# Vision transformer layer with attention and a mixture-of-experts feed-forward

A Trainium2 kernel in raw Bass, and a series of changes to it. Each change is traced through the code, then its result is given.

The kernel embeds 64 images as 2304 tokens in 18 tiles of 128 rows, normalises and projects them, runs attention in 32 steps of two images, and sends the tokens through expert feed-forward networks, first tile by tile and then in 26 packed groups. Five engine programs run side by side; `two_by_two` gives each but sync a software pipeline in which every stage works on an older tile by its lag, with a start and an end written out around a `Fori` that handles two tiles per trip. Buffers come mostly in pairs chosen by tile parity, `VE` holds the variances for the reciprocal square roots that gpsimd computes, and `ARENA` is shared by the first phase and the later ones. Ordering between engines is by semaphores: a producer counts with `then_inc` when it finishes, and a consumer, or the engine that will overwrite the buffer, mostly waits for tile number plus an offset.

## The inputs

The reference program's inputs, by name, type and shape:

~~~text
x: float32 [64, 3, 96, 96]
L0_tok_conv_w: float32 [192, 3, 16, 16]
L0_tok_conv_b: float32 [192]
L0_tok_pos_table: float32 [1024, 192]
L0_attn_Wq: float32 [192, 192]
L0_attn_Wk: float32 [192, 192]
L0_attn_bk: float32 [192]
L0_attn_Wv: float32 [192, 192]
L0_attn_bv: float32 [192]
L0_attn_gq: float32 [192]
L0_attn_gk: float32 [192]
L0_attn_Wo: float32 [192, 192]
L0_attn_bo: float32 [192]
L0_ffn_Ws: float32 [192, 9]
L0_ffn_bs: float32 [9]
L0_ffn_W1: float32 [9, 192, 768]
L0_ffn_b1: float32 [9, 768]
L0_ffn_W2: float32 [9, 768, 192]
L0_ffn_b2: float32 [9, 192]
~~~

## The kernel

This version passes the check below. Parts that the changes do not touch are left out, as marked.

~~~python
from contextlib import ExitStack
import concourse.bass as bass
from concourse import mybir
F32 = mybir.dt.float32
I32 = mybir.dt.int32
ALU = mybir.AluOpType
ACT = mybir.ActivationFunctionType
AX = mybir.AxisListType
P = 128
IMAGES, CHANNELS, SIDE = 64, 3, 96
PATCH = 16
GRID = SIDE // PATCH
SEQ = GRID * GRID
TOKENS = IMAGES * SEQ
TILES = TOKENS // P
D = 192
DB = D - P
PIXELS = CHANNELS * PATCH * PATCH
KC = PIXELS // P
HEADS, HD = 12, 16
HEADS_A = P // HD
PAIRS = HEADS // 2
DFF = 768
FC = DFF // P
FH = DFF // 2
EXPERTS = 9
EPS = 1e-5
GROUPS = (TOKENS + EXPERTS * (P - 1)) // P
STEP_IMAGES = 2
STEPS = IMAGES // STEP_IMAGES
STEP_TOKENS = STEP_IMAGES * SEQ
K2 = 2 * SEQ
TE = TILES * EXPERTS
POS_TABLE_SIDE = 32
CONSTS = {}
_at = 0
for _name, _n in (("ident", P), ("before", P), ("ones", P), ("first", EXPERTS), ("thresholds", TILES),
                  ("groups", GROUPS), ("keep", TE), ("heads_a", HEADS_A), ("heads_b", HEADS - HEADS_A),
                  ("parity", 2)):
    CONSTS[_name] = (_at, _at + _n)
    _at += _n
NCONST = _at
def tile_at(i, k):
    return 2 * i + k, k % 2, i + k // 2
def vit_kernel(nc, patches, conv_w, conv_b, pos, w_qkv, w_o, gq, gk, w_router, w1, w1_rest, w2, b2, consts, out):
    packed = nc.dram_tensor("packed_tokens", (GROUPS * P, D), F32, kind="Internal").ap()
    packed_y = nc.dram_tensor("packed_outputs", (GROUPS * P, D), F32, kind="Internal").ap()
    v_dram = nc.dram_tensor("v_rows", (TOKENS, D), F32, kind="Internal").ap()
    v_by_image = v_dram.rearrange("(n k) d -> k n d", k=SEQ)
    with ExitStack() as ctx:
        def sb(name, cols, dt=F32):
            return ctx.enter_context(nc.sbuf_tensor(name, [P, cols], dt))
        def sem(name):
            return ctx.enter_context(nc.semaphore(name))
        bank = [ctx.enter_context(nc.psum_tensor(f"bank{i}", [P, 512], F32)) for i in range(8)]
# ... lines 56 to 59 left out
        H = sb("H", TILES * D)
        QK = sb("QK", 4 * TOKENS)
        CST = sb("CST", NCONST)
        WO = sb("WO", 2 * D)
        WR = sb("WR", 2 * EXPERTS)
        NEGHALF = sb("NEGHALF", 2)
        LOG = sb("LOG", TE)
        KEEP1 = sb("KEEP1", TILES)
        SHARE = sb("SHARE", TILES)
        SLOT = sb("SLOT", TILES, I32)
        GROUP_EXPERT = sb("GROUP_EXPERT", GROUPS, I32)
        def const(name, rows=P):
            a, b = CONSTS[name]
            return CST[0:rows, a:b]
        ARENA = sb("ARENA", 5800)
        marks = [0]
        def cut(n):
            a = marks[0]
            marks[0] += n
            assert marks[0] <= 5800
            return ARENA[:, a:a + n]
        PT = [cut(KC * P) for _ in range(2)]
        CW = cut(KC * D)
        WQKV = [cut(3 * D) for _ in range(2)]
        XN = [cut(D) for _ in range(2)]
        QKN = [cut(2 * D) for _ in range(2)]
        VST = [cut(D) for _ in range(2)]
        marks[0] = 0
        HS = cut(DFF)
        HT = cut(DFF)
        XR = [cut(D) for _ in range(2)]
        YR = [cut(D) for _ in range(2)]
        OR = [cut(2 * P) for _ in range(2)]
        GR = [cut(D) for _ in range(4)]
        OUTR = [cut(D) for _ in range(4)]
        RT = cut(8 * TE)
        XT = [sb(f"XT{i}", 2 * P) for i in range(2)]
        KR = [sb(f"KR{i}", STEP_IMAGES * HEADS * SEQ) for i in range(2)]
        SB = [sb(f"SB{i}", STEP_IMAGES * PAIRS * SEQ) for i in range(2)]
        PR = [sb(f"PR{i}", STEP_IMAGES * PAIRS * SEQ) for i in range(2)]
        V2 = [sb(f"V2{i}", STEP_IMAGES * D) for i in range(2)]
        VS = [sb(f"VS{i}", STEP_IMAGES * D) for i in range(2)]
        NP2 = STEP_IMAGES * PAIRS
        MX = sb("MX", NP2)
        SM = sb("SM", NP2)
        RC = sb("RC", NP2)
        R2 = sb("R2", 2 * NP2)
        GAIN = sb("GAIN", 4)
        GM = sb("GM", HEADS)
        STH = sb("STH", 6)
        STQK = sb("STQK", 12)
        MVH = [sb(f"MVH{i}", 2) for i in range(2)]
        MVQK = [sb(f"MVQK{i}", 4) for i in range(2)]
        RSH = [sb(f"RSH{i}", 1) for i in range(2)]
        RSQK = [sb(f"RSQK{i}", 2) for i in range(2)]
        VE = sb("VE", 3)
        CB = sb("CB", D)
        SMALL = sb("SMALL", 16 * TILES)
        SMALLE = sb("SMALLE", 8 * EXPERTS)
        GCMP = sb("GCMP", GROUPS * EXPERTS)
        QA, QB = QK[:, 0:TOKENS], QK[:, TOKENS:2 * TOKENS]
        KA, KB = QK[:, 2 * TOKENS:3 * TOKENS], QK[:, 3 * TOKENS:4 * TOKENS]
        XN2 = QK[:, 2 * TOKENS:2 * TOKENS + TILES * D]
        COMMON = QK[:, 0:2 * TOKENS].rearrange("p (g n) -> p g n", g=2)
# ... lines 124 to 129 left out
        gains_ready = sem("gains_ready")
        set_up = sem("set_up")
        h_set = sem("h_set")
        conv_done = sem("conv_done")
        h_added = sem("h_added")
        h_stats = sem("h_stats")
        h_aggr = sem("h_aggr")
        h_rstd = sem("h_rstd")
        xn_ready = sem("xn_ready")
        h_plus_xn = sem("h_plus_xn")
        xt_transposed = sem("xt_transposed")
        xt_copied = sem("xt_copied")
        qk_done = sem("qk_done")
        v_done = sem("v_done")
        v_copied = sem("v_copied")
        v_stored = [sem(f"v_stored{i}") for i in range(2)]
        qk_stats = sem("qk_stats")
        qk_aggr = sem("qk_aggr")
        qk_rstd = sem("qk_rstd")
        qk_normed = sem("qk_normed")
        qkT_done = sem("qkT_done")
        qkT_copied = sem("qkT_copied")
        waited = sem("waited")
        ve_h = sem("ve_h")
        ve_qk = sem("ve_qk")
        kr_ready = sem("kr_ready")
        scores_done = sem("scores_done")
        max_ready = sem("max_ready")
        s_shifted = sem("s_shifted")
        exp_done = sem("exp_done")
        denom = sem("denom")
        v2_in = [sem(f"v2_in{i}") for i in range(2)]
        vs_ready = sem("vs_ready")
        pv_done = sem("pv_done")
        o_copied = sem("o_copied")
# ... lines 165 to 168 left out
        h2_aggr = sem("h2_aggr")
        h2_rstd = sem("h2_rstd")
        xn2_ready = sem("xn2_ready")
        xn2_saved = sem("xn2_saved")
# ... lines 173 to 186 left out
        ranks_done = sem("ranks_done")
        slots_ready = sem("slots_ready")
        groups_ready = sem("groups_ready")
        zeroed = sem("zeroed")
        packed_zeroed = sem("packed_zeroed")
        scattered = sem("scattered")
        xr_in = [sem(f"xr_in{i}") for i in range(2)]
        y_stored = [sem(f"y_stored{i}") for i in range(2)]
        gathered = [sem(f"gathered{i}") for i in range(4)]
        mixed = sem("mixed")
        out_stored = [sem(f"out_stored{i}") for i in range(4)]
        block = ctx.enter_context(nc.Block())
        def ride(e):
            e.sem_inc(waited, 1)
        def two_by_two(e, step, lags, tiles):
            last = max(lags)
            first = last + 2 + (tiles - last) % 2
            for s in range(first):
                step(0, [s - lag if s >= lag else None for lag in lags])
            with e.Fori(0, (tiles - first) // 2) as i:
                for u in range(2):
                    step(i, [first + u - lag for lag in lags])
            for s in range(tiles, tiles + last):
                step(0, [s - lag if s - lag < tiles else None for lag in lags])
        @block.sync
        def _(sp):
            sp.dma_start(PT[0], patches[0]).then_inc(patch_in[0], 16)
            sp.dma_start(CW, conv_w).then_inc(patch_w_in, 16)
            sp.dma_start(PT[1], patches[1]).then_inc(patch_in[1], 16)
            sp.dma_start(H[:], pos).then_inc(pos_in, 16)
            sp.dma_start(CB[:], conv_b).then_inc(pos_in, 16)
            sp.dma_start(CST[:], consts).then_inc(consts_in, 16)
            sp.dma_start(WQKV[0], w_qkv[0:P]).then_inc(patch_w_in, 16)
            sp.dma_start(WQKV[1][0:DB + 1], w_qkv[P:D + 1]).then_inc(patch_w_in, 16)
            for row, g in enumerate((gq, gk)):
                sp.dma_start(GAIN[:, row:row + 1], g[0:P]).then_inc(mixer_w_in, 16)
                sp.dma_start(GAIN[0:DB, 2 + row:3 + row], g[P:D]).then_inc(mixer_w_in, 16)
            def patch_step(i, ks):
                if ks[0] is not None:
                    t, par, half = tile_at(i, ks[0])
                    sp.wait_ge(conv_done, t - 1)
                    sp.dma_start(PT[par], patches[bass.ds(t, 1)].rearrange("a p n -> (a p) n")).then_inc(patch_in[par], 16)
                t, par, half = tile_at(i, ks[1])
                sp.wait_ge(v_copied, t + 1)
                sp.dma_start(v_dram[bass.ds(t * P, P)], VST[par]).then_inc(v_stored[par], 16)
            with sp.Fori(0, (TILES - 2) // 2) as i:
                for u in range(2):
                    patch_step(i, [2 + u, u])
            for u in range(2):
                patch_step(0, [None, TILES - 2 + u])
            for dst, src in ((WO[:, 0:D], w_o[0:P]), (WO[0:DB + 1, D:2 * D], w_o[P:D + 1]),
                             (WR[:, 0:EXPERTS], w_router[0:P]), (WR[0:DB + 1, EXPERTS:2 * EXPERTS], w_router[P:D + 1])):
                sp.dma_start(dst, src).then_inc(mixer_w_in, 16)
            for par in range(2):
                sp.wait_ge(v_stored[par], 16 * TILES // 2)
            def v2_load(a, par):
                for copy in range(2):
                    sp.dma_start(V2[par][copy * SEQ:copy * SEQ + SEQ, :].rearrange("p (n d) -> p n d", n=STEP_IMAGES),
                                 v_by_image[:, bass.ds(a * STEP_IMAGES, STEP_IMAGES), :]).then_inc(v2_in[par], 16)
            for a in range(2):
                v2_load(a, a)
            with sp.Fori(0, (STEPS - 2) // 2) as i:
                for u in range(2):
                    a = 2 * i + 2 + u
                    sp.wait_ge(vs_ready, a - 1)
                    v2_load(a, u)
            sp.wait_ge(scattered, 16 * TILES)
            for r in range(2):
                sp.dma_start(XR[r], packed[r * P:r * P + P]).then_inc(xr_in[r], 16)
            with sp.Fori(0, (GROUPS - 2) // 2) as i:
                for u in range(2):
                    sp.wait_ge(ffn_t_done, TILES + 2 * i + u + 1)
                    sp.dma_start(XR[u], packed[bass.ds((2 * i + u + 2) * P, P)]).then_inc(xr_in[u], 16)
                    sp.wait_ge(y_used, TILES + 2 * i + u + 1)
                    sp.dma_start(packed_y[bass.ds((2 * i + u) * P, P)], YR[u]).then_inc(y_stored[u], 16)
            for r in range(GROUPS - 2, GROUPS):
                sp.wait_ge(y_used, TILES + r + 1)
                sp.dma_start(packed_y[r * P:r * P + P], YR[r % 2]).then_inc(y_stored[r % 2], 16)
            for t in range(TILES):
                sp.wait_ge(mixed, t + 1)
                sp.dma_start(out[t * P:t * P + P], OUTR[t % 4]).then_inc(out_stored[t % 4], 16)
            for ring in range(4):
                sp.wait_ge(out_stored[ring], 16 * len(range(ring, TILES, 4)))
        @block.tensor
        def _(pe):
            ident = const("ident")
            def conv(i, k):
# ... lines 274 to 277 left out
                for c in range(KC):
                    last = pe.matmul(bank[par][:, 0:D], PT[par][:, c * P:c * P + P], CW[:, c * D:c * D + D],
                                     start=c == 0, stop=c == KC - 1)
                last.then_inc(conv_done, 1)
            def transpose_tile(src, dst):
                pe.transpose(dst[:, 0:P], src[:, 0:P], ident)
                return pe.transpose(dst[0:DB, P:2 * P], src[:, P:D], ident)
            def transpose_xn(i, k):
                t, par, half = tile_at(i, k)
                pe.wait_ge(xn_ready, t + 1)
                if k >= 1:
                    pe.wait_ge(xt_copied, t)
                transpose_tile(XN[par], bank[2]).then_inc(xt_transposed, 1)
            def project(i, k):
                t, par, half = tile_at(i, k)
                pe.wait_ge(xt_copied, t + 1)
                if k >= 2:
                    pe.wait_ge(qk_normed, t - 1)
                x = XT[par]
                pe.matmul(bank[3 + par][:, 0:2 * D], x[:, 0:P], WQKV[0][:, 0:2 * D], start=True, stop=False)
                pe.matmul(bank[3 + par][:, 0:2 * D], x[0:DB + 1, P:2 * P], WQKV[1][0:DB + 1, 0:2 * D], start=False, stop=True).then_inc(qk_done, 1)
                if k >= 1:
                    pe.wait_ge(v_copied, t)
                pe.matmul(bank[5][:, 0:D], x[:, 0:P], WQKV[0][:, 2 * D:3 * D], start=True, stop=False)
                pe.matmul(bank[5][:, 0:D], x[0:DB + 1, P:2 * P], WQKV[1][0:DB + 1, 2 * D:3 * D], start=False, stop=True).then_inc(v_done, 1)
            def transpose_qk(i, k):
                t, par, half = tile_at(i, k)
# ... lines 305 to 309 left out
                for j in range(2):
                    last = pe.transpose(bank[6][0:DB, (2 + j) * P:(3 + j) * P], n[:, j * D + P:j * D + D], ident)
                last.then_inc(qkT_done, 1)
            def patch_step(i, ks):
                for stage, k in zip((conv, transpose_qk, project, transpose_xn), ks):
                    if k is not None:
                        stage(i, k)
            pe.sem_inc(qkT_done, 2)
            pe.wait_ge(consts_in, 16)
            pe.wait_ge(patch_w_in, 48)
            pe.wait_ge(set_up, 2)
            two_by_two(pe, patch_step, (0, 4, 2, 1), TILES)
            def scores(i, k):
# ... lines 323 to 326 left out
                ka = KR[par][:, 0:STEP_IMAGES * HEADS_A * SEQ]
                kb = KR[par][0:DB, STEP_IMAGES * HEADS_A * SEQ:]
                for n in range(STEP_IMAGES):
                    for j in range(PAIRS):
# ... lines 331 to 333 left out
                        else:
                            at = n * (HEADS - HEADS_A) * SEQ + (j - HEADS_A // 2) * K2
                            keys, queries = kb[:, at:at + K2], QB[0:DB, bass.ds(a * STEP_TOKENS + n * SEQ, SEQ)]
                        o = (n * PAIRS + j) * SEQ
                        last = pe.matmul(bank[par][0:K2, o:o + SEQ], keys, queries, start=True, stop=True)
                last.then_inc(scores_done, 1)
            def weigh_v(i, k):
                a, par, half = tile_at(i, k)
                pe.wait_ge(vs_ready, a + 1)
                pe.wait_ge(o_copied, a + 1)
                for n in range(STEP_IMAGES):
                    for j in range(PAIRS):
# ... lines 346 to 348 left out
                        last = pe.matmul(bank[2 + par][row:row + 32, col:col + SEQ], VS[par][0:K2, at * 32:at * 32 + 32],
                                         PR[par][0:K2, at * SEQ:at * SEQ + SEQ], start=True, stop=True)
                last.then_inc(pv_done, 1)
            def attention_step(i, ks):
                for stage, k in zip((scores, weigh_v), ks):
                    if k is not None:
                        stage(i, k)
# ... lines 356 to 359 left out
            def project_o(i, k):
# ... lines 361 to 365 left out
                pe.matmul(bank[0][:, 0:D], o[:, 0:P], WO[:, 0:D], start=True, stop=False)
                pe.matmul(bank[0][:, 0:D], o[0:DB + 1, P:2 * P], WO[0:DB + 1, D:2 * D], start=False, stop=True).then_inc(w_done, 1)
            def ffn_transpose(n, par, guard):
                if guard:
                    pe.wait_ge(ffn_xt, n)
                transpose_tile(XR[par], bank[1]).then_inc(ffn_t_done, 1)
# ... lines 372 to 380 left out
            def ffn_turn(n, guard):
                if guard:
                    pe.wait_ge(ht_copied, n)
                for g in range(2):
                    pe.wait_ge(gelu_done, 2 * n + 1 + g)
                    for c in range(FC // 2):
                        last = pe.transpose(bank[4 + g][:, c * P:c * P + P], HS[:, g * FH + c * P:g * FH + c * P + P], ident)
                    last.then_inc(ht_done, 1)
            def ffn_down(n, expert, guard):
                pe.wait_ge(ht_copied, n + 1)
                if guard:
                    pe.wait_ge(y_used, n)
                for c in range(FC):
                    last = pe.matmul(bank[6][:, 0:D], HT[:, c * P:c * P + P], W2[:, bass.ds((expert * FC + c) * D, D)],
                                     start=c == 0, stop=c == FC - 1)
                last.then_inc(y_done, 1)
            def route(t, par, guard):
                if guard:
                    pe.wait_ge(log_copied, t)
                x = XT[par]
                pe.matmul(bank[7][:, 0:EXPERTS], x[:, 0:P], WR[:, 0:EXPERTS], start=True, stop=False)
                pe.matmul(bank[7][:, 0:EXPERTS], x[0:DB + 1, P:2 * P], WR[0:DB + 1, EXPERTS:2 * EXPERTS],
                          start=False, stop=True).then_inc(router_done, 1)
            def mixer_step(i, ks):
                kw, kt, kf, kh = ks
                if kh is not None:
                    ffn_turn(tile_at(i, kh)[0], kh >= 1)
                if kf is not None:
                    t, par, half = tile_at(i, kf)
                    ffn_up(t, par, 0, kf >= 1)
                    route(t, par, kf >= 1)
                if kw is not None:
                    project_o(i, kw)
                if kh is not None:
                    ffn_down(tile_at(i, kh)[0], 0, kh >= 1)
                if kt is not None:
                    t, par, half = tile_at(i, kt)
                    pe.wait_ge(xn2_ready, t + 1)
                    ffn_transpose(t, par, kt >= 1)
# ... lines 420 to 448 left out
        def _(act):
            def load_experts():
                act.dma_start(W1A[:], w1).then_inc(expert_w_in, 16)
                act.dma_start(W1B[0:DB + 1, :], w1_rest).then_inc(expert_w_in, 16)
                act.dma_start(W2[:], w2).then_inc(expert_w_in, 16)
                act.dma_start(B2[:], b2).then_inc(expert_w_in, 16)
            def copy_xt(src, par):
                act.activation(XT[par][:, 0:P], src[:, 0:P], ACT.Copy)
                return act.activation(XT[par][0:DB, P:2 * P], src[0:DB, P:2 * P], ACT.Copy)
            def patch_step(i, ks):
                kx, kv, kq = ks
                if kx is not None:
                    t, par, half = tile_at(i, kx)
                    act.wait_ge(xt_transposed, t + 1)
                    if kx >= 2:
                        act.wait_ge(v_done, t - 1)
                    copy_xt(bank[2], par).then_inc(xt_copied, 1)
                if kv is not None:
                    t, par, half = tile_at(i, kv)
                    act.wait_ge(v_done, t + 1)
                    if kv >= 2:
                        act.wait_ge(v_stored[par], 16 * half)
                    act.activation(VST[par], bank[5][:, 0:D], ACT.Copy).then_inc(v_copied, 1)
                if kq is not None:
                    t, par, half = tile_at(i, kq)
                    act.wait_ge(qkT_done, t + 3)
                    qk = QK[:, :].rearrange("p (j g n) -> p j g n", j=2, g=2)
                    act.activation(qk[:, :, 0, bass.ds(t * P, P)],
                                   bank[6][:, 0:2 * P].rearrange("p (j n) -> p j n", j=2), ACT.Copy)
                    act.activation(qk[0:DB, :, 1, bass.ds(t * P, P)],
                                   bank[6][0:DB, 2 * P:4 * P].rearrange("p (j n) -> p j n", j=2), ACT.Copy).then_inc(qkT_copied, 1)
            act.sem_inc(qkT_copied, 1)
            act.sem_inc(o_copied, 2)
            act.wait_ge(patch_w_in, 48)
            act.wait_ge(consts_in, 16)
            load_experts()
            two_by_two(act, patch_step, (1, 2, 4), TILES)
            def attention_step(i, ks):
                ke, ko = ks
                if ke is not None:
                    a, par, half = tile_at(i, ke)
                    act.wait_ge(s_shifted, a + 1)
                    if ke >= 2:
                        act.wait_ge(pv_done, a - 1)
                    act.activation(PR[par][0:K2, :], SB[par][0:K2, :], ACT.Exp, scale=HD ** -0.5).then_inc(exp_done, 1)
                if ko is not None:
                    a, par, half = tile_at(i, ko)
                    act.wait_ge(pv_done, a + 1)
                    act.activation(QA[:, bass.ds(a * STEP_TOKENS, STEP_TOKENS)], bank[2 + par][:, 0:STEP_TOKENS], ACT.Copy)
                    act.activation(QB[0:DB, bass.ds(a * STEP_TOKENS, STEP_TOKENS)],
                                   bank[2 + par][0:DB, STEP_TOKENS:2 * STEP_TOKENS], ACT.Copy).then_inc(o_copied, 1)
            two_by_two(act, attention_step, (0, 2), STEPS)
            def gelu(n, guard):
# ... lines 502 to 506 left out
            def mixer_step(i, ks):
                ko, kx, kg = ks
                if ko is not None:
                    t, par, half = tile_at(i, ko)
                    if ko >= 2:
                        act.wait_ge(w_done, t - 1)
                    act.activation(OR[par][:, 0:P], QA[:, bass.ds(t * P, P)], ACT.Copy)
                    act.activation(OR[par][0:DB, P:2 * P], QB[0:DB, bass.ds(t * P, P)], ACT.Copy).then_inc(or_ready, 1)
                if kg is not None:
                    gelu(tile_at(i, kg)[0], kg >= 1)
                if kx is not None:
                    t, par, half = tile_at(i, kx)
                    act.wait_ge(ffn_t_done, t + 1)
                    if kx >= 2:
                        act.wait_ge(router_done, t - 1)
                    copy_xt(bank[1], par).then_inc(ffn_xt, 1)
            act.wait_ge(o_copied, STEPS + 2)
            act.wait_ge(set_up, 4)
            two_by_two(act, mixer_step, (0, 1, 2), TILES)
            act.wait_ge(log_shifted, 1)
# ... lines 527 to 529 left out
                if kg is not None:
                    gelu(TILES + tile_at(i, kg)[0], True)
                if kx is not None:
                    n, par, half = tile_at(i, kx)
                    act.wait_ge(ffn_t_done, TILES + n + 1)
                    act.wait_ge(f1_done, 2 * (TILES + n - 1))
                    copy_xt(bank[1], par).then_inc(ffn_xt, 1)
            two_by_two(act, group_step, (0, 1), GROUPS)
        @block.vector
        def _(dve):
            def norm(dst, src, mv, rstd):
                return dve.tensor_scalar(dst, src, mv[:, 0:1], rstd, ALU.subtract, ALU.mult)
            for par in range(2):
                dve.memset(XT[par][DB:DB + 1, P:2 * P], 1.0).then_inc(set_up, 1)
            dve.wait_ge(consts_in, 16)
            dve.wait_ge(mixer_w_in, 64)
            dve.tensor_scalar(GM[:, 0:HEADS_A], const("heads_a"), GAIN[:, 0:1], GAIN[:, 1:2], ALU.mult, ALU.mult)
            dve.tensor_scalar(GM[0:DB, HEADS_A:HEADS], const("heads_b", DB), GAIN[0:DB, 2:3], GAIN[0:DB, 3:4],
                              ALU.mult, ALU.mult).then_inc(gains_ready, 1)
            dve.wait_ge(h_set, 1)
            def patch_step(i, ks):
                kh, kn, ks_, kq = ks
                if kn is not None:
                    t, par, half = tile_at(i, kn)
                    dve.wait_ge(h_rstd, t + 1)
                    if kn >= 2:
                        dve.wait_ge(xt_transposed, t - 1)
                        dve.wait_ge(h_plus_xn, t - 1)
                    norm(XN[par], H[:, bass.ds(t * D, D)], MVH[par], RSH[par][:, 0:1]).then_inc(xn_ready, 1)
                if kq is not None:
                    t, par, half = tile_at(i, kq)
                    dve.wait_ge(qk_rstd, t + 1)
                    dve.wait_ge(qkT_done, t + 1)
                    norm(QKN[par][:, 0:D], bank[3 + par][:, 0:D], MVQK[par][:, 0:2], RSQK[par][:, 0:1])
                    norm(QKN[par][:, D:2 * D], bank[3 + par][:, D:2 * D], MVQK[par][:, 2:4], RSQK[par][:, 1:2]).then_inc(qk_normed, 1)
                if kh is not None:
                    t, par, half = tile_at(i, kh)
                    dve.wait_ge(conv_done, t + 1)
                    h = H[:, bass.ds(t * D, D)]
                    dve.tensor_tensor(h, bank[par][:, 0:D], h, ALU.add).then_inc(h_added, 1)
                if ks_ is not None:
                    t, par, half = tile_at(i, ks_)
                    dve.wait_ge(qk_done, t + 1)
                    for j in range(2):
                        last = dve.bn_stats(STQK[:, 6 * j:6 * j + 6], bank[3 + par][:, j * D:j * D + D])
                    last.then_inc(qk_stats, 1)
                if kh is not None:
                    t, par, half = tile_at(i, kh)
                    dve.wait_ge(h_added, t + 1)
                    ride(dve)
                    dve.bn_stats(STH[:, :], H[:, bass.ds(t * D, D)]).then_inc(h_stats, 1)
                if ks_ is not None:
                    t, par, half = tile_at(i, ks_)
                    dve.wait_ge(qk_stats, t + 1)
                    ride(dve)
                    for j in range(2):
                        last = dve.bn_aggr(MVQK[par][:, 2 * j:2 * j + 2], STQK[:, 6 * j:6 * j + 6])
                    last.then_inc(qk_aggr, 1)
                if kh is not None:
                    t, par, half = tile_at(i, kh)
                    dve.wait_ge(h_stats, t + 1)
                    ride(dve)
                    dve.bn_aggr(MVH[par][:, :], STH[:, :]).then_inc(h_aggr, 1)
            two_by_two(dve, patch_step, (0, 1, 2, 4), TILES)
            def attention_step(i, ks):
                km, kd = ks
                if kd is not None:
                    a, par, half = tile_at(i, kd)
                    dve.wait_ge(exp_done, a + 1)
                    dve.reduce_sum(SM[0:K2, :], PR[par][0:K2, :].rearrange("p (m q) -> p m q", q=SEQ), axis=AX.X).then_inc(denom, 1)
                if km is not None:
                    a, par, half = tile_at(i, km)
                    dve.wait_ge(scores_done, a + 1)
                    dve.reduce_max(MX[0:K2, :], bank[par][0:K2, 0:NP2 * SEQ].rearrange("p (m q) -> p m q", q=SEQ), axis=AX.X).then_inc(max_ready, 1)
                if kd is not None:
                    dve.wait_ge(denom, 3 * tile_at(i, kd)[0] + 1)
                    dve.reciprocal(RC[0:K2, :], SM[0:K2, :]).then_inc(denom, 1)
                if km is not None:
                    a, par, half = tile_at(i, km)
                    dve.wait_ge(max_ready, a + 1)
                    dve.tensor_tensor(SB[par][0:K2, :].rearrange("p (m q) -> p m q", q=SEQ),
                                      bank[par][0:K2, 0:NP2 * SEQ].rearrange("p (m q) -> p m q", q=SEQ),
                                      MX[0:K2, :].unsqueeze(2).to_broadcast([K2, NP2, SEQ]), ALU.subtract).then_inc(s_shifted, 1)
                if kd is not None:
                    a, par, half = tile_at(i, kd)
                    dve.wait_ge(denom, 3 * a + 2)
                    dve.tensor_tensor(R2[0:K2, :].rearrange("p (m h) -> p m h", h=2),
                                      RC[0:K2, :].unsqueeze(2).to_broadcast([K2, NP2, 2]),
                                      const("parity", K2).unsqueeze(1).to_broadcast([K2, NP2, 2]), ALU.mult).then_inc(denom, 1)
                    dve.wait_ge(denom, 3 * a + 3)
                    dve.wait_ge(v2_in[par], 32 * (half + 1))
                    dve.tensor_tensor(VS[par][0:K2, :].rearrange("p (m d) -> p m d", d=HD),
                                      V2[par][0:K2, :].rearrange("p (m d) -> p m d", d=HD),
                                      R2[0:K2, :].unsqueeze(2).to_broadcast([K2, 2 * NP2, HD]), ALU.mult).then_inc(vs_ready, 1)
            two_by_two(dve, attention_step, (0, 1), STEPS)
            def take_ht(n, guard):
                if guard:
                    dve.wait_ge(y_done, n)
                for g in range(2):
                    dve.wait_ge(ht_done, 2 * n + 1 + g)
                    last = dve.tensor_copy(HT[:, g * FH:g * FH + FH], bank[4 + g][:, 0:FH])
                last.then_inc(ht_copied, 1)
            def mixer_step(i, ks):
                kw, kn, kl, kh = ks
                if kh is not None:
                    take_ht(tile_at(i, kh)[0], kh >= 1)
                if kn is not None:
                    t, par, half = tile_at(i, kn)
                    dve.wait_ge(h2_rstd, t + 1)
                    if kn >= 2:
                        dve.wait_ge(ffn_t_done, t - 1)
                        dve.wait_ge(xn2_saved, t - 1)
                    norm(XR[par], H[:, bass.ds(t * D, D)], MVH[par], RSH[par][:, 0:1]).then_inc(xn2_ready, 1)
                if kl is not None:
                    t, par, half = tile_at(i, kl)
                    dve.wait_ge(router_done, t + 1)
                    dve.tensor_copy(LOG[:, bass.ds(t * EXPERTS, EXPERTS)], bank[7][:, 0:EXPERTS]).then_inc(log_copied, 1)
                if kw is not None:
                    t, par, half = tile_at(i, kw)
                    dve.wait_ge(w_done, t + 1)
                    h = H[:, bass.ds(t * D, D)]
                    dve.tensor_tensor(h, bank[0][:, 0:D], h, ALU.add).then_inc(h2_added, 1)
                    dve.wait_ge(h2_added, t + 1)
                    ride(dve)
                    dve.bn_stats(STH[:, :], h).then_inc(h2_stats, 1)
                    dve.wait_ge(h2_stats, t + 1)
                    ride(dve)
                    dve.bn_aggr(MVH[par][:, :], STH[:, :]).then_inc(h2_aggr, 1)
                if kh is not None:
                    t, par, half = tile_at(i, kh)
                    dve.wait_ge(y_done, t + 1)
                    dve.tensor_tensor(COMMON[:, :, bass.ds(t * (D // 2), D // 2)],
                                      bank[6][:, 0:D].rearrange("p (g n) -> p g n", g=2),
                                      B2[:, 0:D].rearrange("p (g n) -> p g n", g=2), ALU.add).then_inc(y_used, 1)
            dve.wait_ge(h_plus_xn, TILES)
            for par in range(2):
                dve.memset(OR[par][DB:DB + 1, P:2 * P], 1.0).then_inc(set_up, 1)
            two_by_two(dve, mixer_step, (0, 1, 2, 3), TILES)
            steps = [0]
            def then(ins):
                steps[0] += 1
                ins.then_inc(rt, 1)
                dve.wait_ge(rt, steps[0])
            def te(n):
                return RT[:, n * TE:n * TE + TE]
            def by_tile(ap):
                return ap.rearrange("p (t e) -> p t e", e=EXPERTS)
            def by_expert(ap):
                return ap.rearrange("p (e t) -> p e t", t=TILES)
            def over_e(ap):
                return ap.unsqueeze(2).to_broadcast([P, TILES, EXPERTS])
            def over_t(ap):
                return ap.unsqueeze(1).to_broadcast([P, TILES, EXPERTS])
            def small(n):
                return SMALL[:, n * TILES:n * TILES + TILES]
            def per_e(n):
                return SMALLE[:, n * EXPERTS:n * EXPERTS + EXPERTS]
# ... lines 687 to 691 left out
            then(dve.tensor_tensor(by_tile(scratch), by_tile(LOG[:, :]), over_e(top), ALU.is_equal))
            then(dve.tensor_tensor(by_tile(scratch), by_tile(scratch), over_t(const("first")), ALU.mult))
            then(dve.reduce_max(pick, by_tile(scratch), axis=AX.X))
            dve.tensor_tensor(by_tile(onehot), over_t(const("first")), over_e(pick), ALU.is_equal).then_inc(chosen, 1)
            dve.wait_ge(log_exp, 1)
            then(dve.reduce_sum(total, by_tile(exped), axis=AX.X))
# ... lines 698 to 731 left out
            for t in range(TILES):
                last = dve.scalar_tensor_tensor(out=H[:, t * D:t * D + D].rearrange("p (g n) -> p g n", g=2),
                                                in0=COMMON[:, :, t * (D // 2):(t + 1) * (D // 2)], scalar=KEEP1[:, t:t + 1],
                                                in1=H[:, t * D:t * D + D].rearrange("p (g n) -> p g n", g=2), op0=ALU.mult, op1=ALU.add)
            then(last)
            def group_step(i, ks):
                kh, = ks
# ... lines 739 to 746 left out
                group_step(0, [n])
            with dve.Fori(0, (GROUPS - 2) // 2) as i:
                for u in range(2):
                    group_step(i, [2 + u])
            for t in range(TILES):
                dve.wait_ge(gathered[t % 4], 16 * (t // 4 + 1))
                if t >= 4:
                    dve.wait_ge(out_stored[t % 4], 16 * (t // 4))
                dve.scalar_tensor_tensor(out=OUTR[t % 4], in0=GR[t % 4], scalar=SHARE[:, t:t + 1], in1=H[:, t * D:t * D + D],
                                         op0=ALU.mult, op1=ALU.add).then_inc(mixed, 1)
        @block.gpsimd
        def _(pool):
            pool.memset(NEGHALF[:, :], -0.5).then_inc(zeroed, 1)
            pool.memset(SB[0][:, 0:D], 0.0).then_inc(zeroed, 1)
            pool.wait_ge(pos_in, 32)
            pool.tensor_tensor(H[:, :].rearrange("p (t d) -> p t d", d=D), H[:, :].rearrange("p (t d) -> p t d", d=D),
                               CB[:, :].unsqueeze(1).to_broadcast([P, TILES, D]), ALU.add).then_inc(h_set, 1)
            pool.wait_ge(zeroed, 2)
            pool.dma_start(packed.rearrange("(g p) d -> p g d", p=P),
                           SB[0][:, 0:D].unsqueeze(1).to_broadcast([P, GROUPS, D])).then_inc(packed_zeroed, 16)
            def patch_step(i, ks):
                kh, kq, kx = ks
                if kh is not None:
                    t, par, half = tile_at(i, kh)
                    if kh >= 1:
                        pool.wait_ge(h_rstd, t)
                    pool.wait_ge(h_aggr, t + 1)
                    ride(pool)
                    pool.tensor_scalar(VE[:, 0:1], MVH[par][:, 1:2], EPS, None, ALU.add).then_inc(ve_h, 1)
                if kq is not None:
                    t, par, half = tile_at(i, kq)
                    if kq >= 1:
                        pool.wait_ge(qk_rstd, t)
                    pool.wait_ge(qk_aggr, t + 1)
                    ride(pool)
                    pool.tensor_scalar(VE[:, 1:3], MVQK[par].rearrange("p (j s) -> p j s", s=2)[:, :, 1], EPS, None, ALU.add).then_inc(ve_qk, 1)
                if kh is not None:
                    t, par, half = tile_at(i, kh)
                    pool.wait_ge(ve_h, t + 1)
                    pool.tensor_tensor(RSH[par][:, :], VE[:, 0:1], NEGHALF[:, 0:1], ALU.pow).then_inc(h_rstd, 1)
                if kq is not None:
                    t, par, half = tile_at(i, kq)
                    pool.wait_ge(ve_qk, t + 1)
                    pool.tensor_tensor(RSQK[par][:, :], VE[:, 1:3], NEGHALF[:, 0:2], ALU.pow).then_inc(qk_rstd, 1)
                if kx is not None:
                    t, par, half = tile_at(i, kx)
                    pool.wait_ge(xn_ready, t + 1)
                    h = H[:, bass.ds(t * D, D)]
                    pool.tensor_tensor(h, h, XN[par], ALU.add).then_inc(h_plus_xn, 1)
# ... lines 796 to 799 left out
            def spread(a, par, guard):
                if guard:
                    pool.wait_ge(scores_done, a - 1)
                width = HEADS_A * SEQ
                for n in range(STEP_IMAGES):
                    pool.tensor_tensor(KR[par][:, n * width:(n + 1) * width].rearrange("p (h q) -> p h q", q=SEQ),
                                       KA[:, bass.ds(a * STEP_TOKENS + n * SEQ, SEQ)].unsqueeze(1).to_broadcast([P, HEADS_A, SEQ]),
                                       GM[:, 0:HEADS_A].unsqueeze(2).to_broadcast([P, HEADS_A, SEQ]), ALU.mult)
                base, hb = STEP_IMAGES * width, HEADS - HEADS_A
                for n in range(STEP_IMAGES):
                    last = pool.tensor_tensor(KR[par][0:DB, base + n * hb * SEQ:base + (n + 1) * hb * SEQ].rearrange("p (h q) -> p h q", q=SEQ),
                                              KB[0:DB, bass.ds(a * STEP_TOKENS + n * SEQ, SEQ)].unsqueeze(1).to_broadcast([DB, hb, SEQ]),
                                              GM[0:DB, HEADS_A:HEADS].unsqueeze(2).to_broadcast([DB, hb, SEQ]), ALU.mult)
                last.then_inc(kr_ready, 1)
            for a in range(2):
                spread(a, a, False)
            with pool.Fori(0, (STEPS - 2) // 2) as i:
                for u in range(2):
                    spread(2 * i + 2 + u, u, True)
            def mixer_step(i, ks):
                kh, kx = ks
                if kh is not None:
                    t, par, half = tile_at(i, kh)
                    if kh >= 1:
                        pool.wait_ge(h2_rstd, t)
                    pool.wait_ge(h2_aggr, t + 1)
                    ride(pool)
                    pool.tensor_scalar(VE[:, 0:1], MVH[par][:, 1:2], EPS, None, ALU.add).then_inc(ve_h, 1)
                    pool.wait_ge(ve_h, TILES + t + 1)
                    pool.tensor_tensor(RSH[par][:, :], VE[:, 0:1], NEGHALF[:, 0:1], ALU.pow).then_inc(h2_rstd, 1)
                if kx is not None:
                    t, par, half = tile_at(i, kx)
                    pool.wait_ge(xn2_ready, t + 1)
                    pool.tensor_copy(XN2[:, bass.ds(t * D, D)], XR[par]).then_inc(xn2_saved, 1)
            two_by_two(pool, mixer_step, (0, 1), TILES)
            pool.wait_ge(slots_ready, 1)
            pool.wait_ge(xn2_saved, TILES)
            for t in range(TILES):
                pool.indirect_dma_start(packed, bass.IndirectOffsetOnAxis(ap=SLOT[:, t:t + 1], axis=0),
# ... lines 839 to 846 left out
def _consts(np):
    c = np.zeros((P, NCONST), np.float32)
    def put(name, value):
        a, b = CONSTS[name]
        c[:, a:b] = value
    put("ident", np.eye(P))
    put("before", np.triu(np.ones((P, P)), 1))
    put("ones", 1.0)
    put("first", np.arange(EXPERTS, 0, -1))
    put("thresholds", np.arange(TILES) * P)
    put("groups", np.arange(GROUPS))
    put("keep", np.tile(np.arange(TILES) > 0, EXPERTS))
# ... lines 859 to 863 left out
def _position_rows(np):
    edges = np.arange(1.0 / POS_TABLE_SIDE, 1.0, 1.0 / POS_TABLE_SIDE, dtype=np.float32)
    at = np.searchsorted(edges, np.arange(0.0, 1.0 - 1e-06, 1.0 / GRID, dtype=np.float32), side="right")
    return (at[:, None] * POS_TABLE_SIDE + at).reshape(-1)
def kernel(**inputs):
# ... lines 869 to 872 left out
    def with_row(w, b):
        return np.concatenate([w, b[None]], axis=0)
# ... lines 875 to 880 left out
    pos = np.tile(pos, (IMAGES, 1)).reshape(TILES, P, D).transpose(1, 0, 2).reshape(P, TILES * D)
    w1 = g["L0_ffn_W1"].transpose(1, 0, 2).reshape(D, EXPERTS * DFF)
    arrays = {
        "patches": x,
        "conv_w": g["L0_tok_conv_w"].reshape(D, KC, P).transpose(2, 1, 0).reshape(P, KC * D),
        "conv_b": np.tile(g["L0_tok_conv_b"], (P, 1)),
# ... lines 887 to 895 left out
        "b2": np.tile(g["L0_ffn_b2"].reshape(1, -1), (P, 1)),
# ... lines 897 to 900 left out
    args = [nc.dram_tensor(k, v.shape, F32, kind="ExternalInput").ap() for k, v in arrays.items()]
    out = nc.dram_tensor("out", (TOKENS, D), F32, kind="ExternalOutput").ap()
# ... lines 903 to 906 left out
~~~

## The check

Each version is built for the chip and then run in the instruction-level simulator with its race detector on. The run must end, and the outputs must be finite and agree with the reference within bounds. A version can fail by a data race (a PSUM bank conflict among them), a semaphore race, a deadlock, NaN or inf, wrong values, a read of memory that it has not written, or a refusal by the build. The simulator fills memory that was never written with NaN and refuses most reads of bytes that still belong to an earlier tile.

## Change 1, to the kernel above

~~~diff
--- before.py
+++ after.py
@@ -768,8 +768,6 @@
                 kh, kq, kx = ks
                 if kh is not None:
                     t, par, half = tile_at(i, kh)
-                    if kh >= 1:
-                        pool.wait_ge(h_rstd, t)
                     pool.wait_ge(h_aggr, t + 1)
                     ride(pool)
                     pool.tensor_scalar(VE[:, 0:1], MVH[par][:, 1:2], EPS, None, ALU.add).then_inc(ve_h, 1)
~~~

The change removes the wait on `h_rstd` that the gpsimd `patch_step` made before it rewrites `VE[:, 0:1]` for the next tile. Two things are to be checked: whether `h_aggr` reaches `t + 1` only after the previous tile's `pow` has read `VE[:, 0:1]`, and whether the wait on `ve_h` still gives each `pow` the value of its own tile.

Pool's `pow` for tile t - 1 brings `h_rstd` to t. Vector `patch_step` has lags (0, 1, 2, 4), so step s holds kh = s and kn = s - 1. The kn stage stands first: `dve.wait_ge(h_rstd, t + 1)` with t = s - 1 holds the queue until `h_rstd` is s. Later in the same step `bn_aggr` into `MVH[par]` brings `h_aggr` to s + 1. For tile 5, `h_aggr` 6 therefore follows `h_rstd` 5, which is the finished `pow` of tile 4. That `pow` has read `VE[:, 0:1]` before `pool.wait_ge(h_aggr, t + 1)` passes. Tile 0 has no predecessor.

`ve_h` rises once per tile, when the `tensor_scalar` finishes. The `pow` of tile t waits for t + 1, so its own value is in place. The next rewrite needs `h_aggr` t + 2, which vector counts only after `h_rstd` t + 1, the end of this same `pow`. No later value can slip in. Pool `mixer_step` starts at `ve_h` 19, after the 18 counts of `patch_step`, and keeps its `h2_rstd` wait.

Verdict: it passes the check.

Result: the version passed the check.

## Change 2, on top of change 1

~~~diff
--- before.py
+++ after.py
@@ -761,7 +761,7 @@
             pool.wait_ge(pos_in, 32)
             pool.tensor_tensor(H[:, :].rearrange("p (t d) -> p t d", d=D), H[:, :].rearrange("p (t d) -> p t d", d=D),
                                CB[:, :].unsqueeze(1).to_broadcast([P, TILES, D]), ALU.add).then_inc(h_set, 1)
-            pool.wait_ge(zeroed, 2)
+            pool.wait_ge(zeroed, 1)
             pool.dma_start(packed.rearrange("(g p) d -> p g d", p=P),
                            SB[0][:, 0:D].unsqueeze(1).to_broadcast([P, GROUPS, D])).then_inc(packed_zeroed, 16)
             def patch_step(i, ks):
@@ -769,7 +769,6 @@
                 if kh is not None:
                     t, par, half = tile_at(i, kh)
                     pool.wait_ge(h_aggr, t + 1)
-                    ride(pool)
                     pool.tensor_scalar(VE[:, 0:1], MVH[par][:, 1:2], EPS, None, ALU.add).then_inc(ve_h, 1)
                 if kq is not None:
                     t, par, half = tile_at(i, kq)
~~~

The change lowers the gpsimd wait on `zeroed` from 2 to 1 and drops the `ride` call between the `h_aggr` wait and the `tensor_scalar` on `MVH`. Two things are to be checked: whether `zeroed` at 1 means that the memset of `SB[0]` has finished before the DMA into `packed` reads it, and whether the `h_aggr` wait alone orders that `tensor_scalar` after `bn_aggr`.

Pool's first two instructions are the memsets of `NEGHALF` and `SB[0]`, each with `.then_inc(zeroed, 1)`. The count reaches 1 with `NEGHALF` alone and 2 only when `SB[0]` is also cleared. `pool.wait_ge(zeroed, 1)` therefore passes while the `SB[0]` memset may still be open. The `H` addition between them counts `h_set`, for which pool does not wait, and standing earlier on the pool queue is not completion: one core can move on while another still writes its share. The DMA into `packed` then has the DMA engines read `SB[0][:, 0:D]`, with no wait that shows the write of the zeros finished. This is a data race on `SB[0]`.

At the second place, `bn_aggr` into `MVH[par]` counts `h_aggr` once per tile, on completion. `pool.wait_ge(h_aggr, t + 1)` still stands directly before the `tensor_scalar`, and `ride` only added 1 to `waited`. The read of `MVH` stays ordered, so this place holds. The unguarded read of `SB[0]` decides.

Verdict: it fails with a data race.

Result: the version failed with a data race.

~~~text
RaceCondition: Single-core race (core 0)
READ(SB0) without proper synchronization with prior op WRITE(SB0) which is Pool instruction #6, but this READ is only synchronized with Pool instructions through #5. The current op is SDMA packets on SWDGE queue 0 (qPoolDynamic) engines 0,1,2,3,4,5,6,7,8,9,10,11,12,13,14,15 (#0 on engine 0).
Prior Instruction I-3023 :  PL Memset out=[dt.float32@SB0_set:[[432, 128], [1, 192]]] mode=Const constant=0  update:S[zeroed]++1
Current Instruction I-3027 :  PL DMACopy wait:S[zeroed]>=1 out=[dt.float32@packed_tokens_set:[[192, 128], [24576, 26], [1, 192]]] in=[dt.float32@SB0_set:[[432, 128], [0, 26], [1, 192]]] queue=qPoolDynamic mode=Copy oob_is_err=True cce_op=AluOpType.bypass single_packet=False ant_dge_precooked=False  update:S[packed_zeroed]+=16
~~~

## Change 3, on top of change 1

~~~diff
--- before.py
+++ after.py
@@ -769,14 +769,10 @@
                 if kh is not None:
                     t, par, half = tile_at(i, kh)
                     pool.wait_ge(h_aggr, t + 1)
-                    ride(pool)
                     pool.tensor_scalar(VE[:, 0:1], MVH[par][:, 1:2], EPS, None, ALU.add).then_inc(ve_h, 1)
                 if kq is not None:
                     t, par, half = tile_at(i, kq)
-                    if kq >= 1:
-                        pool.wait_ge(qk_rstd, t)
                     pool.wait_ge(qk_aggr, t + 1)
-                    ride(pool)
                     pool.tensor_scalar(VE[:, 1:3], MVQK[par].rearrange("p (j s) -> p j s", s=2)[:, :, 1], EPS, None, ALU.add).then_inc(ve_qk, 1)
                 if kh is not None:
                     t, par, half = tile_at(i, kh)
~~~

The change removes both `ride` calls from the gpsimd `patch_step`, and with them the wait on `qk_rstd` before `VE[:, 1:3]` is rewritten. Two things are to be checked: whether the waits on `h_aggr` and `qk_aggr` alone order the reads of `MVH` and `MVQK` after `bn_aggr`, and whether the previous tile's `pow` has read `VE[:, 1:3]` before the next `tensor_scalar` overwrites it.

`bn_aggr` into `MVH[par]` counts `h_aggr` once per tile on completion, and the second of the two into `MVQK[par]` counts `qk_aggr`, on a strict FIFO queue. Pool's waits for t + 1 stand directly before the two reading `tensor_scalar` calls; `ride` only raised `waited`. These reads are ordered.

For `VE[:, 1:3]`, the `pow` of tile 0 brings `qk_rstd` to 1, and the rewrite for tile 1 waits for `qk_aggr` 2. Vector's lags are (0, 1, 2, 4): step 3 counts `qk_aggr` 2, while the first vector wait on `qk_rstd` comes in step 4. So `qk_aggr` 2 does not show that tile 0's `pow` has read. The gap lasts to the end: `qk_aggr` 18 comes in step 19 after a wait for `qk_rstd` 16, tile 16's `pow` gives 17, and `h_aggr` made its last count in step 17.

The write of `VE` is unordered against that read. By the Trainium skill, "GPSIMD Engine Reference", each core finishes its share before the next instruction, so a chip would keep this pair in order; the race detector requires a wait.

Verdict: it fails with a data race.

Result: the version failed with a data race.

~~~text
RaceCondition: Single-core race (core 0)
WRITE(VE) without proper synchronization with prior op READ(VE) which is Pool instruction #18, but this WRITE is only synchronized with Pool instructions through #17.
Prior Instruction I-3045 :  PL TensorTensor wait:S[ve_qk]>=1 out=[dt.float32@RSQK0_set:[[2, 128], [1, 2]]] in=[dt.float32@VE_set+1:[[3, 128], [1, 2]], dt.float32@NEGHALF_set:[[2, 128], [1, 2]]] op=AluOpType.pow  update:S[qk_rstd]++1
Current Instruction I-3051 :  PL TensorScalarPtr wait:S[qk_aggr]>=2 out=[dt.float32@VE_set+1:[[3, 128], [1, 2]]] in=[dt.float32@MVQK1_set+1:[[4, 128], [2, 2]], 0.00001] op0=AluOpType.add reverse0=False op1=AluOpType.bypass reverse1=False apply_transpose=False is_tensor_scalar_addr=False is_scalar_tensor_tensor=False is_tensor_tensor_scan=False negate_second_output=False  update:S[ve_qk]++1
~~~
